# Height transform rebuilt from 32×32 matmul tiles, with PSUM banks reassigned and the scaling and high/low split of the second weights moved off the Pool engine

A Trainium2 kernel in raw Bass, reviewed for correctness before it was run.

## The reference

~~~python
import numpy as np
import jax
import jax.numpy as jnp
def _softmax(x, axis=-1):
    return jax.nn.softmax(x, axis=axis)
def _gelu(x):
    return jax.nn.gelu(x, approximate=True)
def _silu(x):
    return jax.nn.silu(x)
def _sigmoid(x):
    return jax.nn.sigmoid(x)
def _layernorm(x, axis=-1, eps=1e-05):
    m = jnp.mean(x, axis=axis, keepdims=True)
    v = jnp.var(x, axis=axis, keepdims=True)
    return (x - m) / jnp.sqrt(v + eps)
def _scatter_add(tgt, idx, src, axis=0):
    return tgt.at[idx].add(src)
def _segment_sum(src, seg, n):
    return jax.ops.segment_sum(src, seg, n)
kernel_name = 'mk_conv_preact_d1_conv_nhwc768_r2_8650c2'
def setup_inputs(seed: int=0):
    np.random.seed(seed)
    _w = jnp.asarray
    def _rec_inputs():
        import jax
        import jax.numpy as jnp
        _gk = jax.random.key(seed)
        x = -0.0002221 + 1 * jax.random.normal(jax.random.fold_in(_gk, 1), (8, 32, 32, 384), jnp.float32)
        return x
    x = _rec_inputs()
    def _L0_conv_setup():
        import jax, jax.numpy as jnp
        import numpy as np
        DIM = 384
        NUM_BLOCKS = 4
        BLOCK = DIM // NUM_BLOCKS
        SCALE = 0.02
        def _block_mul(t, w):
            return jnp.einsum('...bd,bdk->...bk', t, w)
        key = jax.random.key(seed)
        ks = jax.random.split(key, 7)
        x = jax.random.normal(ks[0], (8, 32, 32, DIM), dtype=jnp.float32)
        w1 = SCALE * jax.random.normal(ks[1], (2, NUM_BLOCKS, BLOCK, BLOCK), dtype=jnp.float32)
        b1 = SCALE * jax.random.normal(ks[2], (2, NUM_BLOCKS, BLOCK), dtype=jnp.float32)
        w2 = SCALE * jax.random.normal(ks[3], (2, NUM_BLOCKS, BLOCK, BLOCK), dtype=jnp.float32)
        b2 = SCALE * jax.random.normal(ks[4], (2, NUM_BLOCKS, BLOCK), dtype=jnp.float32)
        lim = 1.0 / np.sqrt(DIM)
        bias_w = jax.random.uniform(ks[5], (DIM, DIM), minval=-lim, maxval=lim, dtype=jnp.float32)
        bias_b = jax.random.uniform(ks[6], (DIM,), minval=-lim, maxval=lim, dtype=jnp.float32)
        return {'x': x, 'w1': w1, 'b1': b1, 'w2': w2, 'b2': b2, 'bias_w': bias_w, 'bias_b': bias_b}
    _L0_conv_all = _L0_conv_setup()
    _L0_conv_in = {k: v for k, v in _L0_conv_all.items() if k in ('w1', 'b1', 'w2', 'b2', 'bias_w', 'bias_b')}
    del _L0_conv_all
    return {'x': x, 'L0_conv_w1': _L0_conv_in['w1'], 'L0_conv_b1': _L0_conv_in['b1'], 'L0_conv_w2': _L0_conv_in['w2'], 'L0_conv_b2': _L0_conv_in['b2'], 'L0_conv_bias_w': _L0_conv_in['bias_w'], 'L0_conv_bias_b': _L0_conv_in['bias_b']}
def reference(x, L0_conv_w1, L0_conv_b1, L0_conv_w2, L0_conv_b2, L0_conv_bias_w, L0_conv_bias_b):
    import jax
    import jax.numpy as jnp
    def _L0_conv_ref(x, w1, b1, w2, b2, bias_w, bias_b):
        import jax, jax.numpy as jnp
        import numpy as np
        DIM = 384
        NUM_BLOCKS = 4
        BLOCK = DIM // NUM_BLOCKS
        SCALE = 0.02
        def _block_mul(t, w):
            return jnp.einsum('...bd,bdk->...bk', t, w)
        B, H, W, C = x.shape
        nb = w1.shape[1]
        bs = C // nb
        bias = x @ bias_w.T + bias_b
        xb = x.reshape(B, H, W, nb, bs)
        xf = jnp.fft.rfftn(xb, axes=(1, 2), norm='ortho')
        xr, xi = (xf.real, xf.imag)
        r1 = jax.nn.relu(_block_mul(xr, w1[0]) - _block_mul(xi, w1[1]) + b1[0])
        i1 = jax.nn.relu(_block_mul(xr, w1[1]) + _block_mul(xi, w1[0]) + b1[1])
        r2 = _block_mul(r1, w2[0]) - _block_mul(i1, w2[1]) + b2[0]
        i2 = _block_mul(r2, w2[1]) + _block_mul(i1, w2[0]) + b2[1]
        xc = jax.lax.complex(r2, i2)
        out = jnp.fft.irfftn(xc, s=(H, W), axes=(1, 2), norm='ortho')
        out = out.reshape(B, H, W, C)
        return out + bias
    def _gn(v, G=32, eps=1e-05):
        B_, H_, W_, C_ = v.shape
        g = v.reshape(B_, H_, W_, G, C_ // G)
        m = jnp.mean(g, axis=(1, 2, 4), keepdims=True)
        s = jnp.var(g, axis=(1, 2, 4), keepdims=True)
        return ((g - m) / jnp.sqrt(s + eps)).reshape(v.shape)
    def _ln_c(v, eps=1e-06):
        m = jnp.mean(v, axis=-1, keepdims=True)
        s = jnp.var(v, axis=-1, keepdims=True)
        return (v - m) / jnp.sqrt(s + eps)
    def _ln_t(v, eps=1e-05):
        m = jnp.mean(v, axis=-1, keepdims=True)
        s = jnp.var(v, axis=-1, keepdims=True)
        return (v - m) / jnp.sqrt(s + eps)
    def _to_tokens(v):
        B_, H_, W_, C_ = v.shape
        return v.reshape(B_, H_ * W_, C_)
    def _from_tokens(t, like):
        return t.reshape(like.shape)
    x = x + _L0_conv_ref(_gn(x), L0_conv_w1, L0_conv_b1, L0_conv_w2, L0_conv_b2, L0_conv_bias_w, L0_conv_bias_b)
    return x
_drawn_inputs = setup_inputs
def setup_inputs(seed=0):
    import zlib
    import numpy as np
    out = dict(_drawn_inputs(seed))
    spreads = {}
    factors = {'L0_conv_b1': 8.0}
    for name, (base, spread) in spreads.items():
        noise = np.random.default_rng([zlib.crc32(name.encode()), seed]).standard_normal(out[name].shape)
        drawn = base * np.exp(spread * noise) if base else spread * noise
        out[name] = jnp.asarray(drawn.astype(out[name].dtype))
    for name, factor in factors.items():
        out[name] = (out[name] * factor).astype(out[name].dtype)
    return out
~~~

## The kernel before

This version passed the check below.

Parts that the change does not touch are left out, as marked.

~~~python
import numpy as np
import concourse.bass as bass
from concourse import mybir
from contextlib import ExitStack
BATCHES, SIDE, CH = 8, 32, 384
BLOCKS, BC = 4, 96
GROUP = 12
TILES = 8
NT = 3
KT = NT + 1
PIX = SIDE * SIDE
GN_EPS = 1e-5
ROOT = float(np.sqrt(SIDE))
def by_unit(a):
    a = np.moveaxis(a, -3, -1)
    return np.stack([a[..., 0, :, :, :], np.roll(a[..., 1, :, :, :], 1, axis=-3)], axis=-4)
def fourier_tables():
    w = np.arange(SIDE)
    width = np.zeros((2, 4, SIDE, 2, 2, 2, 16))
    for kind in range(2):
        for j in range(2):
            first = kind == 0 and j == 0
# ... lines 23 to 102 left out
Y_SCALE = 64.0
H_SCALE = 32.0
Z_EVAC = 2.0 ** -7
H_EVAC = 1 / H_SCALE
G_EVAC = 2.0 ** -12
W_TOP = 8.0
TAB, TAB16 = {}, {}
TABW = TAB16W = 0
# ... lines 111 to 154 left out
def spectral_block_kernel(nc, x, w1, b1, b1h, w2, w2t, b2, bias_wt, bias_b, tab_d, tab16_d, marks_d, out):
# ... lines 156 to 158 left out
    ALU = mybir.AluOpType
    ACT = mybir.ActivationFunctionType
    AX = mybir.AxisListType
    ctx = ExitStack()
    with ctx:
        def sb(name, shape, dt=f32):
            return ctx.enter_context(nc.sbuf_tensor(name, shape, dt))
        def sem(name):
            return ctx.enter_context(nc.semaphore(name))
# ... lines 168 to 207 left out
        unscale = sb("unscale", [128, 1])
        def view(buf, at, rows, *dims):
            n = int(np.prod(dims))
            names = "abcd"[:len(dims)]
# ... lines 212 to 219 left out
        w2T = view(g_words, 1536, BC, BLOCKS, 2, BC + 3)
        banks = [ctx.enter_context(nc.psum_tensor(f"bank{i}", [128, 512], f32)) for i in range(8)]
        y_bank = banks[0:2]
        b_bank = banks[2:5]
        c_bank = banks[5:8]
        def rho_bank(j, more):
            return (*b_bank, *(y_bank if more else c_bank[0:2]))[j % 5]
        EARLY = 3
        o_bank = [*b_bank, y_bank[1]]
        def g_bank(gi, more):
            return y_bank[gi] if gi < 2 and not more else c_bank[gi % 3]
        x_loaded = [[sem(f"x_loaded{p}{h}") for h in range(2)] for p in range(2)]
        width_in = sem("width_in")
# ... lines 233 to 273 left out
        SHORT_UNITS = (3, 7)
        Y_ITEMS = 2 * NT
        MEANS, MOMENTS, VAR_READ, CENTRED = 4, 15, 16, 23
        NSTEP = 23
        def T(name, rows=128):
            if name in TAB:
                return tab[0:rows, TAB[name][0]:TAB[name][1]]
# ... lines 281 to 320 left out
        N_ZERO = 6
        WIDTH_COLS = TAB["width"][1]
        def place(part, t):
            return (t + part) % 4
        def rho_columns(s, j):
            return rho[0:BC, s, j // 2, j % 2, :, 16:76]
        def rho_sums(bank):
            return bank[0:BC, :].rearrange("k (t m) -> k t m", t=TILES)[:, :, 0:60]
        def rho_third(s, half, at):
            return rho[0:BC, s, 2 * half:2 * half + 2, :, :, at:at + 12].rearrange("k b a t m -> k (b a t) m")
        def full_units(ct):
            one = yraw[:, ct, 0, 0:384]
            return bass.AP(one.tensor, one.offset, [one.ap[0], [640, 2], one.ap[1]])
        def block_columns(bank, blk):
            if blk < 3:
                return bank[:, 0:3 * BC].rearrange("p (q c i) -> p q c i", q=3, c=3)[:, :, blk, :]
            return bank[:, 3 * BC:CH]
        def rho_x(s, j, bank):
            pairs = []
            for c in range(2):
# ... lines 341 to 343 left out
                    pairs.append((rho[0:BC, s, blk, :, :, at:at + 4].rearrange("k a t m -> k (a t) m"),
                                  src[:, of:of + 64].rearrange("k (t m) -> k t m", m=4)))
                pairs.append((rhoX[0:BC, s, blk, :, 12:14], src[:, 128:132].rearrange("k (a m) -> k a m", m=2)))
            return pairs
        w1_parts = ([w1R[:, s, :, :, :].rearrange("k b a n -> k (b a n)") for s in range(2)], w1raw.rearrange("k b a n -> k (b a n)"), s1[:, :])
        bias_parts = ([biasw[:, s, :, :].rearrange("k b (q p) -> k b q p", q=4) for s in range(2)], biasraw.rearrange("k b (p q) -> k b q p", q=4), sbias[:, :])
        w2_parts = ([w2s[0:BC + 3, s, :, :, :].rearrange("k b a (q i) -> k (b a) i q", q=3) for s in range(2)],
                    w2f[0:BC + 3].rearrange("k b a (i q) -> k (b a) i q", q=3))
        block = ctx.enter_context(nc.Block())
        @block.sync
        def _(sp):
            def load(b, p):
                for h in range(2):
                    sp.dma_start(x_sb[p][:, 4 * h:4 * h + 4, :].rearrange("p t c -> p (t c)"),
# ... lines 358 to 362 left out
            for dst, src in w1_loads():
                sp.dma_start(dst, src).then_inc(w1_in, 16)
            sp.dma_start(tab[:, WIDTH_COLS:TABW], tab_d[:, WIDTH_COLS:TABW]).then_inc(consts_in, 16)
            sp.wait_ge(zeroed, N_ZERO)
            with nc.allow_non_contiguous_dma(reason="one column of 96 per block"):
                for dst, src in w2_loads():
                    sp.dma_start(dst, src).then_inc(w2_in, 16)
            for dst, src in bias_loads():
                sp.dma_start(dst, src).then_inc(bias_in, 16)
            sp.dma_start(tab16[:, :, :], tab16_d).then_inc(tables_in, 16)
            for dst, src in b1_loads():
                sp.dma_start(dst, src).then_inc(b1_in, 16)
            load(1, 1)
            for dst, src in mark_loads():
                sp.dma_start(dst, src).then_inc(marks_in, 16)
            def store(b, tiles=TILES // 2):
                for t in range(0, TILES, tiles):
                    sp.wait_ge(o_ready, 8 * b + 8 + t + tiles)
                    sp.dma_start(out[b, :, t * CH:(t + tiles) * CH],
                                 o_sb[:, t:t + tiles, :].rearrange("p t c -> p (t c)")).then_inc(stored[t // 4], 16)
# ... lines 383 to 396 left out
            for h in range(2):
                sp.wait_ge(stored[h], 16 * BATCHES + 16 * TILES // 2)
        @block.tensor
        def _(pe):
            def mm(o, lhsT, rhs, start, stop, **kw):
                return nc.tensor.matmul(o, lhsT, rhs, start=start, stop=stop, **kw)
            def p1(b, p, m, first=False):
                h, ct = m // NT, m % NT
                if m >= 2 or not first:
                    pe.wait_ge(y_raw, Y_ITEMS * b + m - 1)
                if m == 0 and not first:
                    pe.wait_ge(dve_step, NSTEP * (b - 1) + VAR_READ)
                if m == 1 and not first:
                    pe.wait_ge(o_ready, 8 * b)
                if ct == 0:
                    pe.wait_ge(x_loaded[p][h], (b - p) * 8 + 16)
                for i in range(4):
                    t = 4 * h + i
                    src = x_sb[p][:, t, 128 * ct:128 * ct + 128]
                    last = mm(y_bank[m % 2][:, 128 * i:128 * i + 128], src, width[:, 0 if t == 0 else 1, :], True, True)
                last.then_inc(y_prod, 1)
            def group_mean(src, at):
                mm(y_bank[0][:, at:at + NT], own, src[:, 0:NT], True, False)
                return mm(y_bank[0][:, at:at + NT], block3, src[:, NT:NT + 1].to_broadcast([128, NT]), False, True)
            def mean(b):
                pe.wait_ge(y_raw, Y_ITEMS * (b + 1))
                pe.wait_ge(dve_step, NSTEP * b + MEANS)
                group_mean(mc, 0).then_inc(mean_prod, 1)
            def variance(b):
                pe.wait_ge(dve_step, NSTEP * b + MOMENTS)
                group_mean(qv, 8).then_inc(var_prod, 1)
            def mm3(o, S, W, start, stop, **kw):
                mm(o, S[0], W[0], start, False, **kw)
                mm(o, S[0], W[1], False, False, **kw)
                return mm(o, S[1], W[0], False, stop, **kw)
            def c1(b, p, first):
                pe.wait_ge(yh_ready, NT * b + 2)
                pe.wait_ge(yl_ready, NT * b + 2)
                if first:
                    pe.wait_ge(w1r_ready, 2)
                    pe.wait_ge(w1i_ready, 4)
                for u in range(9):
                    if u == 4:
                        pe.wait_ge(yh_ready, NT * b + 3)
                        pe.wait_ge(yl_ready, NT * b + 3)
                        pe.wait_ge(y3_ready, 16 * NT * (b + 1))
                    if u < 3:
                        pe.wait_ge(o_ready, 8 * b + 5 + u)
                    else:
                        pe.wait_ge(zh_ready, 9 * b + u - 2)
                        pe.wait_ge(zl_ready, 9 * b + u - 2)
                    bank = b_bank[u % 3]
                    if u < 8:
                        half, t = u // 4, u % 4
                        for k in range(2):
                            blk = 2 * half + k
                            K = 128 if blk < 3 else BC
                            o = bank[:, 192 * k:192 * k + 192]
                            for part, w in ((0, w1R), (1, w1I)):
                                at = 128 * place(part, t)
                                S = [y[p][0:K, s, blk, part, at:at + 128] for s in range(2)]
                                W = [w[0:K, s, blk, :, :].rearrange("k a n -> k (a n)") for s in range(2)]
                                last = mm3(o, S, W, part == 0, part == 1)
                    else:
                        for blk in range(BLOCKS):
                            K = 128 if blk < 3 else BC
                            columns = [[y[p][0:K, s, blk, of, 480 - 384 * of:512 - 384 * of] for s in range(2)] for of in range(2)]
                            for part, of in ((0, 0), (0, 1), (1, 0), (1, 1)):
                                at = 64 * part + 32 * of
                                W = [w1R[0:K, s, blk, part, :] for s in range(2)]
                                last = mm3(bank[at:at + 32, 96 * blk:96 * blk + 96], columns[of], W, True, True)
                    last.then_inc(z_prod, 1)
            def p3(b, u, first):
                if first and u == 0:
                    pe.wait_ge(tables_in, 16)
                    pe.wait_ge(w2_forms, 2)
                if u == 0:
                    pe.wait_ge(gh_ready, 8 * b + 7)
                    pe.wait_ge(gl_ready, 8 * b + 7)
                elif u == 1:
                    pe.wait_ge(gh_ready, 8 * b + 8)
                    pe.wait_ge(gl_ready, 8 * b + 8)
                elif u == 2:
                    pe.wait_ge(gh_ready, 8 * b + 6)
                    pe.wait_ge(gl_ready, 8 * b + 6)
                else:
                    pe.wait_ge(spec_sum, 9 * b + u - 2)
                pe.wait_ge(zh_ready, 9 * b + u + 1)
                pe.wait_ge(zl_ready, 9 * b + u + 1)
                rows = BC if u in SHORT_UNITS else 128
                table = xf if u == 8 else height[:, :, int(u in SHORT_UNITS), :]
                mm3(c_bank[u % 3][0:rows, 0:CH], [table[:, s, 0:rows] for s in range(2)],
                    [z[:, s, u, :] for s in range(2)], True, True).then_inc(spec_prod, 1)
            def p4(b, p, more, first):
                for j in range(10):
                    if j == 4:
                        c2_bias(b, p, 0 if more else 2, more, first)
                    if j == 3 and more:
                        pe.wait_ge(y_raw, Y_ITEMS * (b + 2))
                    elif j in (3, 4) and not more:
                        pe.wait_ge(spec_sum, 9 * b + 4 + j)
                    elif j < 3:
                        pe.wait_ge(zh_ready, 9 * b + 7 + j)
                        pe.wait_ge(zl_ready, 9 * b + 7 + j)
                    elif j > 4:
                        pe.wait_ge(rhoh_ready, 10 * b + j - 4)
                        pe.wait_ge(rhol_ready, 10 * b + j - 4)
                    if j in (0, 4, 8):
                        pe.wait_ge(rh_ready, 9 * b + min(j + 4, 9))
                        pe.wait_ge(rl_ready, 9 * b + min(j + 4, 9))
                    bank = rho_bank(j, more)
                    if j < 8:
                        at = BC * (j % 4)
                        for t in range(4):
                            u = 4 * (j // 4) + t
                            K = BC if u in SHORT_UNITS else 128
                            columns = bank[0:BC, :].rearrange("k (t u m) -> k t u m", t=TILES, u=4)[:, :, t, :]
                            last = mm3(columns, [r[0:K, s, u, at:at + BC] for s in range(2)],
                                       [heightT[0:K, s, int(u in SHORT_UNITS), :] for s in range(2)], True, True, skip_group_check=True)
                    else:
                        for c in range(2):
                            blk = 2 * (j - 8) + c
                            last = mm3(bank[0:BC, 132 * c:132 * c + 132], [r[:, s, 8, BC * blk:BC * blk + BC] for s in range(2)],
                                       [xi[:, s, :] for s in range(2)], True, True)
                    last.then_inc(rho_prod, 1)
            def c2_bias(b, p, gi, more, first, cts=range(NT)):
                if first and gi == 0:
                    pe.wait_ge(bias_ready, 1 + NT)
                if gi < 2 and not more:
                    pass
                elif gi < 3:
                    pe.wait_ge(spec_sum, 9 * b + 7 + gi)
                else:
                    pe.wait_ge(gh_ready, 8 * b + 8 + gi - 2)
                    pe.wait_ge(gl_ready, 8 * b + 8 + gi - 2)
                bank = g_bank(gi, more)
                for ct in cts:
                    for of, w in ((0, 0), (0, 1), (1, 0)):
                        for part in range(2):
                            mm(bank[64 * part:64 * part + 64, 0:CH], y[p][:, of, ct, part, gi:512:8], biasw[:, w, ct, :],
                               ct == 0 and of == 0 and w == 0, False, skip_group_check=True)
            def c2_rho(b, gi, more, first):
                if first and gi == 0:
                    pe.wait_ge(w2_ready, 1)
                    pe.wait_ge(marks_in, 16 * N_MARK)
                bank = g_bank(gi, more)
                for blk in range(BLOCKS):
                    columns = block_columns(bank, blk)
                    for ri in range(2):
                        K = BC + 3 if ri == 0 else BC
                        for of, w, rows in ((0, 0, K), (0, 1, K), (1, 0, BC)):
                            if gi == 0:
                                mm(columns[64:128], rhoX[0:rows, of, blk, ri, :], w2s[0:rows, w, blk, ri, :], False, False, skip_group_check=True)
                            for part in range(2):
                                at = 16 * (1 - part)
                                last = mm(columns[64 * part:64 * part + 64], rho[0:rows, of, blk, ri, gi, at:at + 64],
                                          w2s[0:rows, w, blk, 2 * part + ri, :], False, blk == BLOCKS - 1 and ri == 1 and of == 1, skip_group_check=True)
                last.then_inc(g_prod, 1)
            def p6(b, tiles):
                for t in tiles:
                    if t >= 4:
                        pe.wait_ge(o_ready, 8 * b + 8 + t - 3)
                    pe.wait_ge(gh_ready, 8 * b + 8 + t + 1)
                    pe.wait_ge(gl_ready, 8 * b + 8 + t + 1)
                    bank, table = o_bank[t % 4][:, 0:CH], 0 if t == 0 else 1
                    mm(bank, inv[:, 0, table, :], g[:, 0, t, :], True, False)
                    mm(bank, inv[:, 1, table, :], g[:, 0, t, :], False, False)
                    mm(bank, inv_low[:, 0, table, :], g[:, 1, t, :], False, True).then_inc(o_prod, 1)
            def image(b, p, more=True, first=False):
                c1(b, p, first)
                p3(b, 0, first)
                p3(b, 1, first)
                for m in range(7):
                    if more and m < Y_ITEMS:
                        p1(b + 1, 1 - p, m)
                    elif not more and m in (1, 3, 5):
                        c2_bias(b, p, 0, more, first, cts=[m // 2])
                    p3(b, m + 2, first)
                p4(b, p, more, first)
                for gi in range(1, 3 if more else 2):
                    c2_bias(b, p, gi, more, first)
                pe.wait_ge(rhoh_ready, 10 * b + 10)
                pe.wait_ge(rhol_ready, 10 * b + 10)
                for gi in range(8):
# ... lines 581 to 597 left out
            for k in range(2):
                for blk in range(BLOCKS):
                    M = BC + 3 if k == 0 else BC
                    last = mm(c_bank[k][0:M, 96 * blk:96 * blk + 96], w2T[:, blk, k, 0:M], w2raw[0:BC, blk, 1, :], True, True)
                last.then_inc(w2_prod, 1)
            image(0, 0, first=True)
            for b in range(1, BATCHES - 1):
# ... lines 605 to 607 left out
        def _(pool):
            done = [0]
            def do(ins):
                done[0] += 1
                ins.then_inc(pool_prep, 1)
                pool.wait_ge(pool_prep, done[0])
            def all_peak(own, over_all):
                nc.gpsimd.partition_all_reduce(over_all, own, 128, bass.bass_isa.ReduceOp.max).then_inc(peak_reduced, 1)
            pool.wait_ge(peak_ready, 1)
            all_peak(extreme[:, 0:2], peaks1[:, :])
            pool.wait_ge(peak_reduced, 1)
            pool.wait_ge(w2_in, 16 * N_W2)
            pool.wait_ge(consts_in, 16)
            do(nc.gpsimd.tensor_copy(w2f[0:BC, :, 0, :], w2raw[0:BC, :, 0, :]))
            do(nc.gpsimd.tensor_scalar(w2f[0:BC, :, 1, :], w2raw[0:BC, :, 1, :], -1.0, None, ALU.mult))
            do(nc.gpsimd.tensor_scalar(w2f[BC:BC + 3, :, 0, :], w2raw[BC:BC + 3, :, 0, :], rowscale[BC:BC + 3, :], None, ALU.mult))
            pool.wait_ge(second_largest, 2)
            do(nc.gpsimd.tensor_copy(extreme[BC:BC + 3, 4:5], extreme[BC:BC + 3, 2:3]))
            do(nc.gpsimd.memset(extreme[BC:BC + 3, 2:3], 0.0))
            pool.wait_ge(s1_ready, 1)
            do(nc.gpsimd.tensor_tensor(extreme[:, 2:5], extreme[:, 2:5], coef[:, 2:5], ALU.mult))
            do(nc.gpsimd.tensor_scalar(extreme[:, 3:5], extreme[:, 3:5], s1[:, :], None, ALU.mult))
            all_peak(extreme[:, 2:5], peaks2[:, :])
            pool.wait_ge(peak_reduced, 2)
            pool.wait_ge(s2_ready, 1)
            (high, rest), src = w2_parts
            whole = w2f[0:BC + 3].rearrange("k b a n -> k (b a n)")
            do(nc.gpsimd.tensor_scalar(whole, whole, w2scale[0:BC + 3, :], None, ALU.mult))
            do(nc.gpsimd.tensor_copy(high, src))
            nc.gpsimd.tensor_tensor(rest, src, high, ALU.subtract).then_inc(w2_ready, 1)
        @block.scalar
        def _(act):
            def y_copy(b, m):
                h, ct = m // NT, m % NT
                act.wait_ge(y_prod, Y_ITEMS * b + m + 1)
                nc.scalar.activation(yraw[:, ct, :, :].rearrange("k a (m t) -> k (a m) t", t=TILES)[:, :, 4 * h:4 * h + 4],
                                     y_bank[m % 2][:, :].rearrange("k (t m) -> k m t", t=4), ACT.Copy).then_inc(y_raw, 1)
            def square(b, ct):
                act.wait_ge(y_raw, Y_ITEMS * b + NT + ct + 1)
                columns = yraw[:, ct, :, :].rearrange("k a m -> k (a m)")
                if ct:
                    act.wait_ge(y_sq, 2 * NT * b + 2 * ct)
                nc.scalar.activation(junk[:, 0:768].rearrange("k (a m) -> k a m", m=384), full_units(ct),
# ... lines 651 to 654 left out
            def std(b):
                act.wait_ge(dve_step, NSTEP * b + VAR_READ)
                nc.scalar.activation(std_t[:, :], var[:, :], ACT.Sqrt).then_inc(std_ready, 1)
            def y_high(b, p, ct):
                act.wait_ge(dve_step, NSTEP * b + CENTRED)
                nc.scalar.activation(y[p][:, 0, ct, :, :], yraw[:, ct, :, :], ACT.Copy, scale=rstd[:, ct:ct + 1]).then_inc(yh_ready, 1)
            def g_high(b, gi, more):
                act.wait_ge(g_prod, 8 * b + gi + 1)
                nc.scalar.activation(g[:, 0, gi, :], g_bank(gi, more)[:, 0:CH], ACT.Copy, scale=G_EVAC).then_inc(gh_ready, 1)
            def r_high(b, u):
                rows = BC if u in SHORT_UNITS else 128
                act.wait_ge(spec_sum, 9 * b + u + 1)
                nc.scalar.activation(r[0:rows, 0, u, :], rsum[0:rows, u, :], ACT.Relu).then_inc(rh_ready, 1)
            def weight_high(dst, src, scale, ready):
                nc.scalar.activation(dst[0], src, ACT.Copy, scale=scale).then_inc(ready, 1)
            def image(b, p, more=True, first=False):
                for u in range(9):
                    act.wait_ge(z_prod, 9 * b + u + 1)
                    nc.scalar.activation(z[:, 0, u, :], b_bank[u % 3][:, 0:CH], ACT.Copy, scale=Z_EVAC).then_inc(zh_ready, 1)
                r_high(b, 0)
                for m in range(8):
                    if more and m < Y_ITEMS:
                        y_copy(b + 1, m)
                    r_high(b, m + 1)
                    if first and m == 1:
                        act.wait_ge(s2_ready, 1)
                        weight_high(*bias_parts, bias_ready)
                for j in range(10):
                    act.wait_ge(rho_prod, 10 * b + j + 1)
                    bank = rho_bank(j, more)
                    if j < 8:
                        nc.scalar.activation(rho_columns(0, j), rho_sums(bank), ACT.Copy, scale=H_EVAC).then_inc(rhoh_ready, 1)
                        if j % 4 == 3:
                            act.wait_ge(rhoh_ready, 10 * b + j + 1)
                            nc.scalar.activation(rho_third(0, j // 4, 0), rho_third(0, j // 4, 64), ACT.Copy)
                    else:
                        for to, of in rho_x(0, j, bank):
                            last = nc.scalar.activation(to, of, ACT.Copy, scale=H_EVAC)
                        last.then_inc(rhoh_ready, 1)
                if more:
                    square(b + 1, 0)
# ... lines 696 to 709 left out
            act.wait_ge(zeroed, N_ZERO)
            nc.scalar.activation(std_t[:, :], sumsq[:, 0, :], ACT.Sqrt).then_inc(gh_ready, 8)
            for m in range(Y_ITEMS):
                y_copy(0, m)
# ... lines 714 to 716 left out
            for s in range(2):
                act.wait_ge(w1r_ready, s + 1)
                nc.scalar.activation(w1I[:, s, :, 1, :], w1R[:, s, :, 0, :], ACT.Copy).then_inc(w1i_ready, 1)
                nc.scalar.activation(w1I[:, s, :, 0, :], w1R[:, s, :, 1, :], ACT.Copy, scale=-1.0).then_inc(w1i_ready, 1)
            for ct in range(NT):
                y_high(0, 0, ct)
# ... lines 723 to 727 left out
        def _(dve):
            def stat(b, k):
                dve.wait_ge(dve_step, NSTEP * b + k)
            def step(ins):
                ins.then_inc(dve_step, 1)
            def xcols():
                return yraw[:, :, :, :].rearrange("k c a (e m) -> k c (a e) m", m=128)[:, :, 3:5, 96:128]
            constb = const.rearrange("k (o a m) -> k o a m", o=1, a=2).to_broadcast([128, NT, 2, 32])
            def bc(a):
                return a[:, 0:NT].rearrange("k (c o m) -> k c o m", o=1, m=1).to_broadcast([128, NT, 2, 32])
            def low(out, value, factor, high):
                return nc.vector.scalar_tensor_tensor(out=out, in0=value, scalar=factor, in1=high, op0=ALU.mult, op1=ALU.subtract)
            def channel_means(b):
# ... lines 741 to 787 left out
            def y_low(b, p, ct):
                dve.wait_ge(dve_step, NSTEP * b + CENTRED)
                dve.wait_ge(yh_ready, NT * b + ct + 1)
                flat = "k a m -> k (a m)"
                low(y[p][:, 1, ct, :, :].rearrange(flat), yraw[:, ct, :, :].rearrange(flat), rstd[:, ct:ct + 1],
                    y[p][:, 0, ct, :, :].rearrange(flat)).then_inc(yl_ready, 1)
            def spectrum_sum(b, u):
                rows = BC if u in SHORT_UNITS else 128
                dve.wait_ge(spec_prod, 9 * b + u + 1)
                nc.vector.scalar_tensor_tensor(out=rsum[0:rows, u, :], in0=c_bank[u % 3][0:rows, 0:CH], scalar=H_EVAC,
                                               in1=b1s[0:rows, u // 4, :], op0=ALU.mult, op1=ALU.add).then_inc(spec_sum, 1)
            def r_low(b, u):
                rows = BC if u in SHORT_UNITS else 128
                dve.wait_ge(spec_sum, 9 * b + u + 1)
                dve.wait_ge(rh_ready, 9 * b + u + 1)
                nc.vector.scalar_tensor_tensor(out=r[0:rows, 1, u, :], in0=rsum[0:rows, u, :], scalar=0.0, in1=r[0:rows, 0, u, :],
                                               op0=ALU.max, op1=ALU.subtract).then_inc(rl_ready, 1)
            def g_low(b, gi, more):
                dve.wait_ge(g_prod, 8 * b + gi + 1)
                dve.wait_ge(gh_ready, 8 * b + 8 + gi + 1)
                nc.vector.scalar_tensor_tensor(out=g[:, 1, gi, :], in0=g[:, 0, gi, :], scalar=-1 / G_EVAC, in1=g_bank(gi, more)[:, 0:CH],
                                               op0=ALU.mult, op1=ALU.add).then_inc(gl_ready, 1)
            def add_x(b, p, t):
                dve.wait_ge(o_prod, 8 * b + t + 1)
                if t % 4 == 0:
                    dve.wait_ge(stored[t // 4], 16 * b + 16)
                nc.vector.scalar_tensor_tensor(out=o_sb[:, t, :].rearrange("k (p q) -> k p q", q=4),
                                               in0=o_bank[t % 4][:, 0:CH].rearrange("k (q p) -> k p q", q=4), scalar=unscale[:, :],
                                               in1=x_sb[p][:, t, :].rearrange("k (p q) -> k p q", q=4),
                                               op0=ALU.mult, op1=ALU.add).then_inc(o_ready, 1)
            def image(b, p, more=True, first=False):
                for u in range(9):
                    dve.wait_ge(z_prod, 9 * b + u + 1)
                    dve.wait_ge(zh_ready, 9 * b + u + 1)
                    low(z[:, 1, u, :], b_bank[u % 3][:, 0:CH], Z_EVAC, z[:, 0, u, :]).then_inc(zl_ready, 1)
                    if first and u == 1:
                        largest_weight()
                    if first and u == 5:
                        second_scales()
                if first:
                    scale_b1()
                spectrum_sum(b, 0)
                for u in range(1, 9):
                    spectrum_sum(b, u)
                    r_low(b, u - 1)
                    if first and u == 3:
                        bias_low(*bias_parts, bias_ready)
                r_low(b, 8)
                for j in range(10):
                    dve.wait_ge(rho_prod, 10 * b + j + 1)
                    dve.wait_ge(rhoh_ready, 10 * b + j + 1)
                    bank = rho_bank(j, more)
                    if j < 8:
                        low(rho_columns(1, j), rho_sums(bank), H_EVAC, rho_columns(0, j)).then_inc(rhol_ready, 1)
                        if j % 4 == 3:
                            dve.wait_ge(rhol_ready, 10 * b + j + 1)
                            nc.vector.tensor_copy(rho_third(1, j // 4, 0), rho_third(1, j // 4, 64))
                    else:
                        for (to, of), (high, _) in zip(rho_x(1, j, bank), rho_x(0, j, bank)):
                            last = low(to, of, H_EVAC, high)
                        last.then_inc(rhol_ready, 1)
                if more:
                    channel_means(b + 1)
# ... lines 851 to 868 left out
            for a in (w2T[:, :, 0, BC:BC + 3], w2raw[96:99, :, :, :], w2f[96:99, :, :, :], rhoX[0:BC, :, :, :, :],
                      extreme[:, :], sumsq[:, :, :]):
                nc.vector.memset(a, 0.0).then_inc(zeroed, 1)
            nc.vector.memset(qv[:, :], 0.0).then_inc(o_ready, 8)
            nc.vector.memset(dev[:, :], 0.0).then_inc(gl_ready, 8)
            nc.vector.memset(mg[:, :], 0.0).then_inc(stored[0], 16)
            nc.vector.memset(newton[:, :], 0.0).then_inc(stored[1], 16)
            steps = [0]
            def do(ins):
                steps[0] += 1
                ins.then_inc(prep, 1)
                dve.wait_ge(prep, steps[0])
            def scale_of(k, peaks, out):
                dve.wait_ge(peak_reduced, k + 1)
                do(nc.vector.tensor_reduce(power[:, k:k + 1], peaks, AX.X, ALU.max))
                do(nc.vector.tensor_scalar(power[:, k:k + 1], power[:, k:k + 1], 2.0 ** -60, None, ALU.max))
# ... lines 885 to 888 left out
            def first_scale():
# ... lines 890 to 893 left out
                do(nc.vector.tensor_reduce(extreme[0:2 * BLOCKS, 1:2], b1small[:, :], AX.X, ALU.max, apply_absolute_value=True))
                nc.vector.tensor_tensor(extreme[:, 0:2], extreme[:, 0:2], coef[:, 0:2], ALU.mult).then_inc(peak_ready, 1)
                scale_of(0, peaks1[:, :], s1[:, :])
                nc.vector.tensor_copy(newton[:, 1:2], s1[:, :]).then_inc(s1_ready, 1)
            def scale_b1():
                dve.wait_ge(b1_in, 16 * N_B1)
                do(nc.vector.tensor_scalar(b1s[:, :, :], b1s[:, :, :], s1[:, :], 0.5, ALU.mult, ALU.mult))
            def weight_low(dst, src, scale, ready):
                dve.wait_ge(ready, 1)
                low(dst[1], src, scale, dst[0]).then_inc(ready, 1)
            def bias_low(dst, src, scale, ready):
                dve.wait_ge(ready, 1)
                for ct in range(NT):
                    low(dst[1][:, ct], src[:, ct], scale, dst[0][:, ct]).then_inc(ready, 1)
            def second_forms():
                dve.wait_ge(w2_prod, 2)
                dve.wait_ge(pool_prep, 3)
                u_bank = c_bank[0][:, 0:CH].rearrange("k (b n) -> k b n", b=BLOCKS)
                v_bank = c_bank[1][:, 0:CH].rearrange("k (b n) -> k b n", b=BLOCKS)
                do(nc.vector.tensor_copy(w2f[0:BC, :, 2, :], u_bank[0:BC]))
                do(nc.vector.tensor_tensor(w2raw[BC:BC + 3, :, 1, :], w2raw[BC:BC + 3, :, 1, :], u_bank[BC:BC + 3], ALU.add))
                nc.vector.tensor_tensor(w2f[0:BC, :, 3, :], w2raw[0:BC, :, 0, :], v_bank[0:BC], ALU.subtract).then_inc(w2_forms, 1)
                nc.vector.tensor_scalar(w2f[BC:BC + 3, :, 2, :], w2raw[BC:BC + 3, :, 1, :], rowscale[BC:BC + 3, :], None, ALU.mult).then_inc(w2_forms, 1)
            def largest_weight():
                dve.wait_ge(w2_forms, 2)
                nc.vector.tensor_reduce(extreme[0:BC + 3, 2:3], w2f[0:BC + 3, :, :, :], AX.XYZ, ALU.max, apply_absolute_value=True).then_inc(second_largest, 1)
            def largest_bias():
                dve.wait_ge(bias_in, 16 * N_BIAS)
                nc.vector.tensor_reduce(extreme[:, 3:4], biasraw[:, :, :], AX.XY, ALU.max, apply_absolute_value=True).then_inc(second_largest, 1)
            def second_scales():
                scale_of(1, peaks2[:, :], s2[:, :])
                do(nc.vector.scalar_tensor_tensor(out=s12h[:, :], in0=s1[:, :], scalar=0.5, in1=s2[:, :], op0=ALU.mult, op1=ALU.mult))
# ... lines 926 to 928 left out
                do(nc.vector.reciprocal(unscale[:, :], s12h[:, :]))
                nc.vector.tensor_scalar(unscale[:, :], unscale[:, :], 1 / (G_EVAC * H_SCALE), None, ALU.mult).then_inc(s2_ready, 1)
            first_scale()
            channel_means(0)
            (w1_high, _), w1_src, w1_scale = w1_parts
            nc.vector.tensor_scalar(w1_high, w1_src, w1_scale, None, ALU.mult).then_inc(w1r_ready, 1)
            moments(0)
            weight_low(*w1_parts, w1r_ready)
            scales(0)
            for ct in range(NT):
                y_low(0, 0, ct)
            largest_bias()
            second_forms()
            image(0, 0, first=True)
            for b in range(1, BATCHES - 1):
                image(b, b % 2)
            image(BATCHES - 1, 1, more=False)
def rows_of_tiles():
    return np.array([[h for q in (2 * t, 2 * t + 1) for h in ((0, SIDE // 2) if q == 0 else (q, SIDE - q))] for t in range(TILES)])
def kernel(x, L0_conv_w1, L0_conv_b1, L0_conv_w2, L0_conv_b2, L0_conv_bias_w, L0_conv_bias_b):
# ... lines 949 to 965 left out
    for name, a in given.items():
        arrays[f"in_{name}"] = a
        args.append(nc.dram_tensor(f"in_{name}", a.shape, mybir.dt.from_np(a.dtype), kind="ExternalInput").ap())
    args.append(nc.dram_tensor("out_0", (BATCHES, 128, TILES * CH), mybir.dt.float32, kind="ExternalOutput").ap())
# ... lines 970 to 978 left out
~~~

## The change

The change replaces eight of the nine full-array height-transform matmul groups with two batches of 32×32 tiles, in which row tile and bank follow the slot and the output quadrant follows the unit. Each batch then fills four spectral units at once. The first batch is issued inside `c1`, so evacuation, the bias add and the ReLU start while the first block multiply is still running. Banks for the next image's width transform and for the inverse height transform are re-dealt to allow this. The scaling and high/low split of the second weights moves from Pool to ScalarE and VectorE, with `w2f` now stored directly in the grouped column order.

~~~diff
--- before.py
+++ after.py
@@ -222,9 +222,12 @@
         y_bank = banks[0:2]
         b_bank = banks[2:5]
         c_bank = banks[5:8]
         def rho_bank(j, more):
-            return (*b_bank, *(y_bank if more else c_bank[0:2]))[j % 5]
+            return ((*b_bank[0:2], *y_bank, b_bank[2]) if more else (*b_bank, *c_bank[0:2]))[j % 5]
+        def spec_bank(u):
+            return (*c_bank, y_bank[0], *b_bank[0:2], *c_bank)[u]
+        p1_bank = (y_bank[1], b_bank[2])
         EARLY = 3
         o_bank = [*b_bank, y_bank[1]]
         def g_bank(gi, more):
             return y_bank[gi] if gi < 2 and not more else c_bank[gi % 3]
@@ -346,10 +349,14 @@
                 pairs.append((rhoX[0:BC, s, blk, :, 12:14], src[:, 128:132].rearrange("k (a m) -> k a m", m=2)))
             return pairs
         w1_parts = ([w1R[:, s, :, :, :].rearrange("k b a n -> k (b a n)") for s in range(2)], w1raw.rearrange("k b a n -> k (b a n)"), s1[:, :])
         bias_parts = ([biasw[:, s, :, :].rearrange("k b (q p) -> k b q p", q=4) for s in range(2)], biasraw.rearrange("k b (p q) -> k b q p", q=4), sbias[:, :])
-        w2_parts = ([w2s[0:BC + 3, s, :, :, :].rearrange("k b a (q i) -> k (b a) i q", q=3) for s in range(2)],
-                    w2f[0:BC + 3].rearrange("k b a (i q) -> k (b a) i q", q=3))
+        w2_parts = ([w2s[0:BC + 3, s, :, :, :].rearrange("k b a n -> k (b a n)") for s in range(2)],
+                    w2f[0:BC + 3].rearrange("k b a n -> k (b a n)"), w2scale[0:BC + 3, :])
+        def w2_form(first_row, rows, a):
+            return w2f[first_row:first_row + rows, :, a, :].rearrange("k b (q i) -> k b i q", q=3)
+        def by_group(v):
+            return v.rearrange("k b (i q) -> k b i q", q=3)
         block = ctx.enter_context(nc.Block())
         @block.sync
         def _(sp):
             def load(b, p):
@@ -404,17 +411,18 @@
                 h, ct = m // NT, m % NT
                 if m >= 2 or not first:
                     pe.wait_ge(y_raw, Y_ITEMS * b + m - 1)
                 if m == 0 and not first:
-                    pe.wait_ge(dve_step, NSTEP * (b - 1) + VAR_READ)
+                    pe.wait_ge(o_ready, 8 * b)
                 if m == 1 and not first:
-                    pe.wait_ge(o_ready, 8 * b)
+                    pe.wait_ge(zh_ready, 9 * b)
+                    pe.wait_ge(zl_ready, 9 * b)
                 if ct == 0:
                     pe.wait_ge(x_loaded[p][h], (b - p) * 8 + 16)
                 for i in range(4):
                     t = 4 * h + i
                     src = x_sb[p][:, t, 128 * ct:128 * ct + 128]
-                    last = mm(y_bank[m % 2][:, 128 * i:128 * i + 128], src, width[:, 0 if t == 0 else 1, :], True, True)
+                    last = mm(p1_bank[m % 2][:, 128 * i:128 * i + 128], src, width[:, 0 if t == 0 else 1, :], True, True)
                 last.then_inc(y_prod, 1)
             def group_mean(src, at):
                 mm(y_bank[0][:, at:at + NT], own, src[:, 0:NT], True, False)
                 return mm(y_bank[0][:, at:at + NT], block3, src[:, NT:NT + 1].to_broadcast([128, NT]), False, True)
@@ -435,8 +443,10 @@
                 if first:
                     pe.wait_ge(w1r_ready, 2)
                     pe.wait_ge(w1i_ready, 4)
                 for u in range(9):
+                    if u == 6:
+                        p3_half(b, 0, first)
                     if u == 4:
                         pe.wait_ge(yh_ready, NT * b + 3)
                         pe.wait_ge(yl_ready, NT * b + 3)
                         pe.wait_ge(y3_ready, 16 * NT * (b + 1))
@@ -465,40 +475,50 @@
                                 at = 64 * part + 32 * of
                                 W = [w1R[0:K, s, blk, part, :] for s in range(2)]
                                 last = mm3(bank[at:at + 32, 96 * blk:96 * blk + 96], columns[of], W, True, True)
                     last.then_inc(z_prod, 1)
-            def p3(b, u, first):
-                if first and u == 0:
-                    pe.wait_ge(tables_in, 16)
-                    pe.wait_ge(w2_forms, 2)
-                if u == 0:
-                    pe.wait_ge(gh_ready, 8 * b + 7)
-                    pe.wait_ge(gl_ready, 8 * b + 7)
-                elif u == 1:
+            def p3_half(b, half, first):
+                if half == 0:
+                    if first:
+                        pe.wait_ge(tables_in, 16)
+                        pe.wait_ge(w2_forms, 2)
                     pe.wait_ge(gh_ready, 8 * b + 8)
                     pe.wait_ge(gl_ready, 8 * b + 8)
-                elif u == 2:
-                    pe.wait_ge(gh_ready, 8 * b + 6)
-                    pe.wait_ge(gl_ready, 8 * b + 6)
+                    pe.wait_ge(dve_step, NSTEP * b + VAR_READ)
+                    pe.wait_ge(zh_ready, 9 * b + 4)
+                    pe.wait_ge(zl_ready, 9 * b + 4)
                 else:
-                    pe.wait_ge(spec_sum, 9 * b + u - 2)
-                pe.wait_ge(zh_ready, 9 * b + u + 1)
-                pe.wait_ge(zl_ready, 9 * b + u + 1)
-                rows = BC if u in SHORT_UNITS else 128
-                table = xf if u == 8 else height[:, :, int(u in SHORT_UNITS), :]
-                mm3(c_bank[u % 3][0:rows, 0:CH], [table[:, s, 0:rows] for s in range(2)],
-                    [z[:, s, u, :] for s in range(2)], True, True).then_inc(spec_prod, 1)
+                    pe.wait_ge(spec_sum, 9 * b + 2)
+                    pe.wait_ge(zh_ready, 9 * b + 8)
+                    pe.wait_ge(zl_ready, 9 * b + 8)
+                for of, w in ((0, 0), (0, 1), (1, 0)):
+                    for t in (3, 0, 1, 2):
+                        for slot in range(3 if t == 3 else 4):
+                            rows = slice(32 * slot, 32 * slot + 32)
+                            last = mm(spec_bank(4 * half + slot)[32 * t:32 * t + 32, 0:CH], height[rows, w, 0, rows],
+                                      z[rows, of, 4 * half + t, :], of == 0 and w == 0, of == 1, skip_group_check=True)
+                            if of == 1 and t == 2:
+                                last.then_inc(spec_prod, 1)
+            def p3_last(b):
+                pe.wait_ge(spec_sum, 9 * b + 3)
+                pe.wait_ge(zh_ready, 9 * b + 9)
+                pe.wait_ge(zl_ready, 9 * b + 9)
+                mm3(spec_bank(8)[:, 0:CH], [xf[:, s, :] for s in range(2)], [z[:, s, 8, :] for s in range(2)], True, True).then_inc(spec_prod, 1)
             def p4(b, p, more, first):
                 for j in range(10):
                     if j == 4:
                         c2_bias(b, p, 0 if more else 2, more, first)
                     if j == 3 and more:
                         pe.wait_ge(y_raw, Y_ITEMS * (b + 2))
                     elif j in (3, 4) and not more:
                         pe.wait_ge(spec_sum, 9 * b + 4 + j)
-                    elif j < 3:
-                        pe.wait_ge(zh_ready, 9 * b + 7 + j)
-                        pe.wait_ge(zl_ready, 9 * b + 7 + j)
+                    elif j < 2:
+                        pe.wait_ge(spec_sum, 9 * b + 5 + j)
+                    elif j == 2 and more:
+                        pe.wait_ge(spec_sum, 9 * b + 4)
+                    elif j == 2:
+                        pe.wait_ge(zh_ready, 9 * b + 9)
+                        pe.wait_ge(zl_ready, 9 * b + 9)
                     elif j > 4:
                         pe.wait_ge(rhoh_ready, 10 * b + j - 4)
                         pe.wait_ge(rhol_ready, 10 * b + j - 4)
                     if j in (0, 4, 8):
@@ -509,9 +529,9 @@
                         at = BC * (j % 4)
                         for t in range(4):
                             u = 4 * (j // 4) + t
                             K = BC if u in SHORT_UNITS else 128
-                            columns = bank[0:BC, :].rearrange("k (t u m) -> k t u m", t=TILES, u=4)[:, :, t, :]
+                            columns = bank[0:BC, :].rearrange("k (c u m) -> k c u m", u=4, m=4)[:, :, t, :]
                             last = mm3(columns, [r[0:K, s, u, at:at + BC] for s in range(2)],
                                        [heightT[0:K, s, int(u in SHORT_UNITS), :] for s in range(2)], True, True, skip_group_check=True)
                     else:
                         for c in range(2):
@@ -521,9 +541,11 @@
                     last.then_inc(rho_prod, 1)
             def c2_bias(b, p, gi, more, first, cts=range(NT)):
                 if first and gi == 0:
                     pe.wait_ge(bias_ready, 1 + NT)
-                if gi < 2 and not more:
+                if gi == 0 and not more:
+                    pe.wait_ge(spec_sum, 9 * b + 4)
+                elif gi == 1 and not more:
                     pass
                 elif gi < 3:
                     pe.wait_ge(spec_sum, 9 * b + 7 + gi)
                 else:
@@ -536,9 +558,9 @@
                             mm(bank[64 * part:64 * part + 64, 0:CH], y[p][:, of, ct, part, gi:512:8], biasw[:, w, ct, :],
                                ct == 0 and of == 0 and w == 0, False, skip_group_check=True)
             def c2_rho(b, gi, more, first):
                 if first and gi == 0:
-                    pe.wait_ge(w2_ready, 1)
+                    pe.wait_ge(w2_ready, 2)
                     pe.wait_ge(marks_in, 16 * N_MARK)
                 bank = g_bank(gi, more)
                 for blk in range(BLOCKS):
                     columns = block_columns(bank, blk)
@@ -563,16 +585,17 @@
                     mm(bank, inv[:, 1, table, :], g[:, 0, t, :], False, False)
                     mm(bank, inv_low[:, 0, table, :], g[:, 1, t, :], False, True).then_inc(o_prod, 1)
             def image(b, p, more=True, first=False):
                 c1(b, p, first)
-                p3(b, 0, first)
-                p3(b, 1, first)
-                for m in range(7):
-                    if more and m < Y_ITEMS:
+                for m in range(Y_ITEMS):
+                    if more:
                         p1(b + 1, 1 - p, m)
-                    elif not more and m in (1, 3, 5):
-                        c2_bias(b, p, 0, more, first, cts=[m // 2])
-                    p3(b, m + 2, first)
+                    if m == 0:
+                        p3_half(b, 1, first)
+                    if m == 2:
+                        p3_last(b)
+                    if not more and m > 2:
+                        c2_bias(b, p, 0, more, first, cts=[m - 3])
                 p4(b, p, more, first)
                 for gi in range(1, 3 if more else 2):
                     c2_bias(b, p, gi, more, first)
                 pe.wait_ge(rhoh_ready, 10 * b + 10)
@@ -617,32 +640,25 @@
             all_peak(extreme[:, 0:2], peaks1[:, :])
             pool.wait_ge(peak_reduced, 1)
             pool.wait_ge(w2_in, 16 * N_W2)
             pool.wait_ge(consts_in, 16)
-            do(nc.gpsimd.tensor_copy(w2f[0:BC, :, 0, :], w2raw[0:BC, :, 0, :]))
-            do(nc.gpsimd.tensor_scalar(w2f[0:BC, :, 1, :], w2raw[0:BC, :, 1, :], -1.0, None, ALU.mult))
-            do(nc.gpsimd.tensor_scalar(w2f[BC:BC + 3, :, 0, :], w2raw[BC:BC + 3, :, 0, :], rowscale[BC:BC + 3, :], None, ALU.mult))
+            do(nc.gpsimd.tensor_copy(w2_form(0, BC, 0), by_group(w2raw[0:BC, :, 0, :])))
+            do(nc.gpsimd.tensor_scalar(w2_form(0, BC, 1), by_group(w2raw[0:BC, :, 1, :]), -1.0, None, ALU.mult))
+            do(nc.gpsimd.tensor_scalar(w2_form(BC, 3, 0), by_group(w2raw[BC:BC + 3, :, 0, :]), rowscale[BC:BC + 3, :], None, ALU.mult))
             pool.wait_ge(second_largest, 2)
             do(nc.gpsimd.tensor_copy(extreme[BC:BC + 3, 4:5], extreme[BC:BC + 3, 2:3]))
             do(nc.gpsimd.memset(extreme[BC:BC + 3, 2:3], 0.0))
             pool.wait_ge(s1_ready, 1)
             do(nc.gpsimd.tensor_tensor(extreme[:, 2:5], extreme[:, 2:5], coef[:, 2:5], ALU.mult))
             do(nc.gpsimd.tensor_scalar(extreme[:, 3:5], extreme[:, 3:5], s1[:, :], None, ALU.mult))
             all_peak(extreme[:, 2:5], peaks2[:, :])
-            pool.wait_ge(peak_reduced, 2)
-            pool.wait_ge(s2_ready, 1)
-            (high, rest), src = w2_parts
-            whole = w2f[0:BC + 3].rearrange("k b a n -> k (b a n)")
-            do(nc.gpsimd.tensor_scalar(whole, whole, w2scale[0:BC + 3, :], None, ALU.mult))
-            do(nc.gpsimd.tensor_copy(high, src))
-            nc.gpsimd.tensor_tensor(rest, src, high, ALU.subtract).then_inc(w2_ready, 1)
         @block.scalar
         def _(act):
             def y_copy(b, m):
                 h, ct = m // NT, m % NT
                 act.wait_ge(y_prod, Y_ITEMS * b + m + 1)
                 nc.scalar.activation(yraw[:, ct, :, :].rearrange("k a (m t) -> k (a m) t", t=TILES)[:, :, 4 * h:4 * h + 4],
-                                     y_bank[m % 2][:, :].rearrange("k (t m) -> k m t", t=4), ACT.Copy).then_inc(y_raw, 1)
+                                     p1_bank[m % 2][:, :].rearrange("k (t m) -> k m t", t=4), ACT.Copy).then_inc(y_raw, 1)
             def square(b, ct):
                 act.wait_ge(y_raw, Y_ITEMS * b + NT + ct + 1)
                 columns = yraw[:, ct, :, :].rearrange("k a m -> k (a m)")
                 if ct:
@@ -670,16 +686,19 @@
             def image(b, p, more=True, first=False):
                 for u in range(9):
                     act.wait_ge(z_prod, 9 * b + u + 1)
                     nc.scalar.activation(z[:, 0, u, :], b_bank[u % 3][:, 0:CH], ACT.Copy, scale=Z_EVAC).then_inc(zh_ready, 1)
-                r_high(b, 0)
-                for m in range(8):
-                    if more and m < Y_ITEMS:
+                    if u >= 6:
+                        r_high(b, u - 6)
+                for m in range(Y_ITEMS):
+                    if more:
                         y_copy(b + 1, m)
-                    r_high(b, m + 1)
-                    if first and m == 1:
+                    r_high(b, m + 3)
+                    if first and m == 2:
                         act.wait_ge(s2_ready, 1)
                         weight_high(*bias_parts, bias_ready)
+                    if first and m == 4:
+                        weight_high(*w2_parts, w2_ready)
                 for j in range(10):
                     act.wait_ge(rho_prod, 10 * b + j + 1)
                     bank = rho_bank(j, more)
                     if j < 8:
@@ -793,9 +812,9 @@
                     y[p][:, 0, ct, :, :].rearrange(flat)).then_inc(yl_ready, 1)
             def spectrum_sum(b, u):
                 rows = BC if u in SHORT_UNITS else 128
                 dve.wait_ge(spec_prod, 9 * b + u + 1)
-                nc.vector.scalar_tensor_tensor(out=rsum[0:rows, u, :], in0=c_bank[u % 3][0:rows, 0:CH], scalar=H_EVAC,
+                nc.vector.scalar_tensor_tensor(out=rsum[0:rows, u, :], in0=spec_bank(u)[0:rows, 0:CH], scalar=H_EVAC,
                                                in1=b1s[0:rows, u // 4, :], op0=ALU.mult, op1=ALU.add).then_inc(spec_sum, 1)
             def r_low(b, u):
                 rows = BC if u in SHORT_UNITS else 128
                 dve.wait_ge(spec_sum, 9 * b + u + 1)
@@ -821,19 +840,29 @@
                     dve.wait_ge(zh_ready, 9 * b + u + 1)
                     low(z[:, 1, u, :], b_bank[u % 3][:, 0:CH], Z_EVAC, z[:, 0, u, :]).then_inc(zl_ready, 1)
                     if first and u == 1:
                         largest_weight()
-                    if first and u == 5:
-                        second_scales()
+                    if first and u == 3:
+                        largest_bias()
+                    if first and u == 4:
+                        scale_b1()
+                    if u >= 5:
+                        spectrum_sum(b, u - 5)
+                for u in range(4):
+                    r_low(b, u)
+                spectrum_sum(b, 4)
+                spectrum_sum(b, 5)
                 if first:
-                    scale_b1()
-                spectrum_sum(b, 0)
-                for u in range(1, 9):
+                    second_scales()
+                for u in range(6, 9):
                     spectrum_sum(b, u)
-                    r_low(b, u - 1)
-                    if first and u == 3:
+                    r_low(b, u - 2)
+                    if first and u == 7:
                         bias_low(*bias_parts, bias_ready)
+                r_low(b, 7)
                 r_low(b, 8)
+                if first:
+                    weight_low(*w2_parts, w2_ready)
                 for j in range(10):
                     dve.wait_ge(rho_prod, 10 * b + j + 1)
                     dve.wait_ge(rhoh_ready, 10 * b + j + 1)
                     bank = rho_bank(j, more)
@@ -909,12 +938,12 @@
                 dve.wait_ge(w2_prod, 2)
                 dve.wait_ge(pool_prep, 3)
                 u_bank = c_bank[0][:, 0:CH].rearrange("k (b n) -> k b n", b=BLOCKS)
                 v_bank = c_bank[1][:, 0:CH].rearrange("k (b n) -> k b n", b=BLOCKS)
-                do(nc.vector.tensor_copy(w2f[0:BC, :, 2, :], u_bank[0:BC]))
+                do(nc.vector.tensor_copy(w2_form(0, BC, 2), by_group(u_bank[0:BC])))
                 do(nc.vector.tensor_tensor(w2raw[BC:BC + 3, :, 1, :], w2raw[BC:BC + 3, :, 1, :], u_bank[BC:BC + 3], ALU.add))
-                nc.vector.tensor_tensor(w2f[0:BC, :, 3, :], w2raw[0:BC, :, 0, :], v_bank[0:BC], ALU.subtract).then_inc(w2_forms, 1)
-                nc.vector.tensor_scalar(w2f[BC:BC + 3, :, 2, :], w2raw[BC:BC + 3, :, 1, :], rowscale[BC:BC + 3, :], None, ALU.mult).then_inc(w2_forms, 1)
+                nc.vector.tensor_tensor(w2_form(0, BC, 3), by_group(w2raw[0:BC, :, 0, :]), by_group(v_bank[0:BC]), ALU.subtract).then_inc(w2_forms, 1)
+                nc.vector.tensor_scalar(w2_form(BC, 3, 2), by_group(w2raw[BC:BC + 3, :, 1, :]), rowscale[BC:BC + 3, :], None, ALU.mult).then_inc(w2_forms, 1)
             def largest_weight():
                 dve.wait_ge(w2_forms, 2)
                 nc.vector.tensor_reduce(extreme[0:BC + 3, 2:3], w2f[0:BC + 3, :, :, :], AX.XYZ, ALU.max, apply_absolute_value=True).then_inc(second_largest, 1)
             def largest_bias():
@@ -936,9 +965,8 @@
             weight_low(*w1_parts, w1r_ready)
             scales(0)
             for ct in range(NT):
                 y_low(0, 0, ct)
-            largest_bias()
             second_forms()
             image(0, 0, first=True)
             for b in range(1, BATCHES - 1):
                 image(b, b % 2)
~~~

## The check

The check is the build for the chip, then a run in the instruction-level simulator with its race detector on. The run must end, and the outputs must be finite and agree with the reference within bounds. The ways it can end:

A. it passes
B. a data race: two accesses to the same memory (SBUF, PSUM or DRAM) that nothing orders, a PSUM bank conflict among them
C. a semaphore race: a wait that different increments can meet, or an increment or clear that is not ordered with a wait and can change what the wait sees
D. deadlock or hang: instructions wait on each other for ever, whether the build finds the cycle, the simulator stops, or the run times out
E. NaN or inf turns up in an output or on the way
F. wrong values: finite, but they differ from the reference by more than the check allows
G. a read of memory that was never written or still holds another tile's data, or an access out of bounds
H. the build refuses the kernel: no space, an operand or instruction that the hardware rules do not allow, or a check of the builder such as low-precision accumulation
I. the chip stops the program with an error

## The review, before the run

**Layout of the new transform (least trusted).** Unit t, row block `slot` now lands in spectral unit `slot`, quadrant t. This is right only if `height[..., 0, :]` is block-diagonal in contiguous 32s, and that table is not shown.
- `by_unit` moves the fold axis last, so a 32-row block is four folds × eight tiles of one frequency, which fits.
- `p4` compensates. The old column was tile·64 + u·16 + g·4 + m. The new view `(c u m)` gives tile·64 + i·16 + u·4 + m, with i the old unit and u the old slot, so the frequency 4i+u keeps its place.
- The missing pair (3,3) is symmetric, so units 3 and 7 still have 96 rows. Zero columns fall at 60..63, which `rho_sums` drops.
- `b1s[.., u // 4, :]` depends only on the half and the column.

**Tile groups.** Each (slot, t) owns one bank × quadrant, and `start` comes once, on the first pass. The Trainium skill's PSUM page limits the cleared bits to that bank and those quadrants. Within a batch, different row tiles never share a bank. With order (3,0,1,2), the four increments at `of == 1 and t == 2` close slots 0..3. That makes 4+4+1 = 9 per image, matching `spec_prod, 9 * b + u + 1`. Start partition 96 is legal for K=32, and `c1` already writes outputs there.

**Banks, image b.**
- c0..c2 for spec 0–2: `gh_ready`/`gl_ready` 8b+8 mean all earlier g are read.
- y0 for spec 3: `dve_step` VAR_READ covers the mean and variance. `p4` j=2 waits `spec_sum` 9b+4.
- b0, b1 for spec 4, 5: z 9b+8 covers z6 and z7. j=0 and j=1 wait 9b+5 and 9b+6.
- c0, c1 for spec 6, 7 wait 9b+2. c2 for spec 8 waits 9b+3.
- `p1` m=0 in y1: with its argument b+1, `o_ready` is 8b+8, the old t=7. m=1 in b2: z 9b+9, so z8 is out. Later m wait for copy m−2.
- j=3 waits `y_raw` 6(b+2), which frees y1 and also b2 for j=4. j≥5 wait for evacuation j−5.
- Last image: y0 waits 9b+4, b2 waits z 9b+9, c0 and c1 wait 9b+7 and 9b+8. y1 was read by `add_x` before any VectorE work of this image.

**Deadlock.** `p3_half(b,0)` needs only z0–z3. VectorE does `spectrum_sum(0)` after z5, and ScalarE's `r_high(0..2)` follow z6..z8. `p1` m=1 needs zl8, behind sums 0–2 that batch 0 feeds. `r_low(3)` needs `r_high(3)`, which needs only y_copy 0. Batch 1 needs two sums. `p3_last` needs y_copy 0 and sum 2. No cycle appears.

**First image.** `second_largest` reaches 2 at u=3, before `second_scales`. ScalarE's s2 wait at m=2 comes after copies 0–2 and `r_high(5)`, and so after `r_high(3)`, the last `r_high` that VectorE needs before `second_scales`. `bias_ready` reaches 4. `w2_ready` goes ScalarE 1, VectorE 2, and `c2_rho` waits 2. `b1s` is scaled at u=4, before its first read at u=5.

**w2 data.** `w2_form` and `by_group` store source i·3+q at q·32+i, the same final order as before. All four forms are written in rows 0–95, and rows 96–98 are zeroed first. `s2_ready` follows every writer of `w2f`. Its end of life is still fenced by `w2_ready` before g is written.

**Aliases.** `bias_low` now comes after `r_low(5)`, so `rl_ready` ≥ 4 no longer orders it before the rho writes, and sums 4–7 precede it. A race would follow only if `biasraw` shared storage with rho, r or rsum. The hidden `view` lines decide this. Storage idle until the output stage would be safe.

**Numerics.** The same three products are summed. Scaling by ScalarE Copy with a pointer scale is already used by `y_high`.

Chances: A 77%, B 6%, C 1%, D 3%, E 1%, F 7%, G 2%, H 3%, I 0%.

Forecast: A

## The result

The version passed the check. It also gave the right result on a Trainium2 chip.

## Which parts matter

Each of these was run through the same check:

- the change without its part at lines 498 to 525 (from `elif j < 3:`) of the kernel before: failed with a data race ("PsumBankConflict: PSUM bank conflict (core 0): PE WRITE(bank0) and the earlier DVE READ(bank0) both use PSUM bank 0, partitions 0-31, and nothing orders them: the earlier instruction is DVE instruction #720 and engine PE is only synchronized with DVE instructions through #719. Two engines may not access one 2048-byte PSUM bank within the same 32-partition quadrant at the same time, reads included and whether or not their bytes overlap (here partitions 0-95 on DVE and 0-63 on PE): the bank is one single-ported RAM per partition and the hardware does not a")

## Why

The deciding place is `y_bank[0]`, physical bank 0. It now holds spectral unit 3, because `spec_bank(u)` returns `(*c_bank, y_bank[0], *b_bank[0:2], *c_bank)[u]`. In the last image the same bank is also `g_bank(0, more)`.

The order of events in the last image is as follows.
- VectorE runs `low` for u = 8 and then, in the same trip, `spectrum_sum(b, u - 5)` with u − 5 = 3. That sum reads bank 0 on 96 partitions, since unit 3 is in `SHORT_UNITS`.
- TensorE passes `p3_last`, whose waits include `spec_sum, 9 * b + 3` and `zl_ready, 9 * b + 9`. The second proves only the `low` that stands just before the sum of unit 3.
- TensorE then issues `c2_bias` with gi = 0, which writes `bank[64 * part:64 * part + 64, 0:CH]`.

The new branch `if gi == 0 and not more:` with `pe.wait_ge(spec_sum, 9 * b + 4)` covers that one remaining instruction. The run without lines 498 to 525 restores `if gi < 2 and not more: pass`. It failed on bank 0, with PE writing partitions 0-63, DVE reading 0-95, and PE ordered only through DVE instruction #719 while the read is #720. The message names no line, but ranges, bank and the gap of one fit this pair.

That run removed three things together: this wait, the `p4` waits for j < 3, and the new `columns` view. It stopped at the race in the last image, before that image's `p4` and before any output was compared, so it says nothing separate about the `columns` view or about the last image's `p4` waits.

By reading, the `p4` waits carry different weight in different images. For the last image, `rl_ready` at 9b+4 before j = 0 proves the sums through unit 3 only. Units 4 and 5 sit in `b_bank[0]` and `b_bank[1]`, so `spec_sum, 9 * b + 5 + j` is needed there. In earlier images the `y_raw` waits in `p1` reach ScalarE work that follows `r_high(b, 5)`, so those sums are already ordered indirectly. Dropping single waits: not run.

The other risky places hold as follows.
- **Row tiles and banks.** The slot fixes both the input row tile and the bank, and t fixes the output quadrant. Within a batch no two row tiles meet in one bank. Across batches `c_bank[0]` goes from slot 0 to slot 2, and `spec_sum, 9 * b + 2` separates them. In each batch, each bank × quadrant that it writes gets one `start`, on its first product.
- **Counts.** The last product's t = 2 increments once per slot, giving 4 + 4 + 1 = 9 per image. The t order (3, 0, 1, 2) puts that matmul last for every slot.
- **Column order.** The unit now holds the slot, so `p4` must write through `(c u m)`. The old view would put sums at the wrong frequency: finite and wrong. Not run alone.
- **Second weights.** ScalarE's `weight_high(*w2_parts, w2_ready)` gives 1 and VectorE's `weight_low` gives 2, and `c2_rho` waits for 2. The old wait of 1 would not itself cover the low half, though by reading `rhol_ready` at 10b+10, awaited before `for gi in range(8):`, is raised by VectorE work that follows `weight_low` and so orders it indirectly. Not run.

Most of the tables and buffer views are left out above. The block-diagonal form of `height` and the absence of harmful aliases rest on the passing run, not on printed lines.

## On a chip

The version also gave the right result on a Trainium2 chip, so the tile positions, layouts and sums are confirmed there for that run. No chip run of the reduced variant is reported; the Trainium skill's PSUM page says that such a collision raises an error and can give wrong data, sometimes near the edge of the overlap without the error. One right result does not by itself show that every ordering is closed; that rests on the race detector and the waits in the code.

## The review in hindsight

The forecast was right. The step that decided it is the line "Last image: y0 waits 9b+4": the run without that part failed on bank 0, with a PE write and DVE read that match this pair.

The review listed the waits without ranking them. It put the bank shared by `spec_bank(3)` and `g_bank(0, more)` on the same footing as waits that are redundant. For example, it credited `p4` j = 2 with `spec_sum` 9b+4, although `rl_ready` 9b+4 before j = 0 already implies that sum. Asking what TensorE had proven just before `c2_bias` would have shown a margin of exactly one VectorE instruction.

It called the column layout the least trusted place, and its index arithmetic there agrees with the result. Its doubt about `bias_low` and aliases depended on lines left out above and was fairly left open.

## What to carry to other kernels

When PSUM banks are re-dealt, list for each bank the last access of the old use on each engine and the first writer of the new one, separately for the first, middle and last trip, since special trips skip waits that order things elsewhere. Compare the wait's count with the reader's own increment: a wait one instruction short was enough for a bank conflict here. Between unordered accesses of two engines, bank and partition quadrant decide a conflict, not the bytes touched.
